# A change to a kernel

A Trainium2 kernel in raw Bass. Each change is traced through the code before it is run; then its result is given, and at the end why.

## The inputs

From the reference program:

~~~python
kernel_name = 'mk_recurrent_d1_jaxref_r8_69c168'
~~~

The reference program's inputs, by name, type and shape:

~~~text
L0_attn_x: float32 [8, 256, 128]
L0_attn_Wq: float32 [128, 128]
L0_attn_Wk: float32 [128, 128]
L0_attn_Wv: float32 [128, 128]
L0_attn_Wp: float32 [128, 128]
L0_attn_bp: float32 [128]
L0_attn_conv_w: float32 [128, 3]
L0_attn_conv_b: float32 [128]
L0_ffn_Wqkv: float32 [6, 128, 3072]
L0_ffn_q_scale: float32 [6, 64]
L0_ffn_k_scale: float32 [6, 64]
L0_ffn_Wo: float32 [6, 1024, 128]
L0_ffn_ln_g: float32 [6, 128]
L0_ffn_ln_b: float32 [6, 128]
L0_ffn_W1: float32 [6, 128, 682]
L0_ffn_b1: float32 [6, 682]
L0_ffn_W2: float32 [6, 341, 128]
L0_ffn_b2: float32 [6, 128]
~~~

## The kernel

This version passes the check below. Parts that the changes do not touch are left out, as marked.

~~~python
from contextlib import ExitStack
import numpy as np
import concourse.bass as bass
from concourse import mybir
F32 = mybir.dt.float32
F32R = mybir.dt.float32r
BF16 = mybir.dt.bfloat16
ALU = mybir.AluOpType
ACT = mybir.ActivationFunctionType
AX = mybir.AxisListType.X
P = 128
BATCHES, TOKENS, DIM = 8, 256, 128
DEPTH, HEADS, HEAD, WINDOW = 6, 16, 64, 32
INNER = HEADS * HEAD
FF = DIM * 4 * 2 // 3
QK_SCALE = 8.0
ALL = BATCHES * TOKENS
TILES = TOKENS // P
OCTET = 8 * HEAD
PAIRS = OCTET // P
CHUNKS = INNER // P
UNITS = 4
STEPS = DEPTH * BATCHES
LAG = 3
SLICES = 8
SLICE = 3 * INNER // SLICES
FF_ROWS = [min(P, FF - P * i) for i in range((FF + P - 1) // P)]
FF_N = len(FF_ROWS)
MASKED = -1.0e30
SHIFTED = TOKENS + 1
PADDED = TOKENS + 2
# ... lines 32 to 35 left out
TWO = 2 * TOKENS
TWOS = BATCHES // 2
TWO_TILES = TWO // P
STATE = DIM + HEADS
def build(nc, x, wq, wk, wv, wp, bp, conv_w, conv_b, wqkv, q_scale, k_scale, wo, ln_g, ln_b, w1, b1, w2,
          rotary, masks, eye, head_block, out):
    with ExitStack() as ctx:
# ... lines 43 to 46 left out
        def sem(name):
            return ctx.enter_context(nc.semaphore(name))
        x_in = sb("x_in", [P, ALL])
        x_run = sb("x_run", [P, BATCHES, PADDED])
        s_out = sb("s_out", [P, ALL])
# ... lines 52 to 55 left out
        w1_sb = sb("w1_sb", [P, 2 * FF])
        w2_sb = sb("w2_sb", [P, FF_N, DIM])
        b1_sb = sb("b1_sb", [P, DEPTH * 2 * FF_N])
# ... lines 59 to 61 left out
        table = sb("table", [P, DEPTH * 4 * TILES * HEAD])
        ident = sb("ident", [P, P])
        ident_b = sb("ident_b", [P, P], BF16)
        mask_b = sb("mask_b", [P, TILES, 512], BF16)
# ... lines 66 to 76 left out
        qk = sb("qk", [P, 2, 2, OCTET])
        qk_rot = sb("qk_rot", [P, 2, 2, OCTET])
        q_t = sb("q_t", [P, 2, OCTET])
        k_t = sb("k_t", [P, 2, PAIRS, WINDOW + TOKENS])
        prob = sb("prob", [P, 2, OCTET])
        p_bd = sb("p_bd", [P, 2, PAIRS * 4, 2, WINDOW])
        row_max = sb("row_max", [P, 2, 8])
# ... lines 84 to 87 left out
        attn_t = sb("attn_t", [P, CHUNKS, PADDED])
# ... lines 89 to 91 left out
        xn = sb("xn", [P, TOKENS])
        ff_a = sb("ff_a", [P, FF_N, TOKENS])
        ff_g = sb("ff_g", [P, FF_N, TOKENS])
        ff_m = sb("ff_m", [P, FF_N, PADDED])
# ... lines 96 to 115 left out
        ps_q, ps_k, ps_v, ps_qs, ps_tk, ps_po, ps_a, ps_f = (
            bank(n) for n in ("ps_q", "ps_k", "ps_v", "ps_qs", "ps_tk", "ps_po", "ps_a", "ps_f"))
        x_loaded = [sem(f"x_loaded_{p}") for p in range(TWOS)]
        eye_loaded, linear_loaded, table_loaded, mask_loaded = (
            sem(n) for n in ("eye_loaded", "linear_loaded", "table_loaded", "mask_loaded"))
        raw_loaded, out_stored = sem("raw_loaded"), sem("out_stored")
        wo_loaded, w1_loaded, w2_loaded = (sem("wo_loaded_0"), sem("wo_loaded_1")), sem("w1_loaded"), sem("w2_loaded")
        bias_loaded, bias_done, bias_ready = sem("bias_loaded"), sem("bias_done"), sem("bias_ready")
        v_shifted = [sem(f"v_shifted_{j}") for j in range(UNITS)]
        memset_done, zeros_ready = sem("memset_done"), sem("zeros_ready")
        consts_ready, table_ready, w_split, w_rounded = sem("consts_ready"), sem("table_ready"), sem("w_split"), sem("w_rounded")
        pre_mean, pre_centered, pre_squared, pre_var, pre_stepped, pre_logged, pre_started, pre_rstd, pre_spread, pre_normed = (
            sem(n) for n in ("pre_mean", "pre_centered", "pre_squared", "pre_var", "pre_stepped", "pre_logged", "pre_started",
                             "pre_rstd", "pre_spread", "pre_normed"))
        lin_q, lin_k, lin_v, lin_state, lin_read, lin_turned, lin_out = (
            sem(n) for n in ("lin_q", "lin_k", "lin_v", "lin_state", "lin_read", "lin_turned", "lin_out"))
        lin_q_neg, lin_k_neg, lin_q_exp, lin_k_exp, lin_v_kept, lin_centre, lin_stored = (
# ... lines 133 to 138 stand in the diff
        tq_done, tk_done, pt_done, s_done, o_done = sem("tq_done"), sem("tk_done"), sem("pt_done"), sem("s_done"), sem("o_done")
        wo_half_done, wo_done, mean_done, var_done, ff1_done, ff2_done = sem("wo_half_done"), sem("wo_done"), sem("mean_done"), sem("var_done"), sem("ff1_done"), sem("ff2_done")
        rstd_done = sem("rstd_done")
        q_squared, k_squared, v_copied, q_turned, k_turned, p_turned, exp_done, attn_copied = (
            sem(n) for n in ("q_squared", "k_squared", "v_copied", "q_turned", "k_turned", "p_turned", "exp_done", "attn_copied"))
        ssq_logged, rn_started, ln_squared, ff1_copied, gelu_done, silu_exp = (
            sem(n) for n in ("ssq_logged", "rn_started", "ln_squared", "ff1_copied", "gelu_done", "silu_exp"))
        q_scaled, k_scaled, ssq_done, ssq_clamped, rn_step, rnorm_done = (
            sem(n) for n in ("q_scaled", "k_scaled", "ssq_done", "ssq_clamped", "rn_step", "rnorm_done"))
        max_done, sub_done, sum_done, inv_done = sem("max_done"), sem("sub_done"), sem("sum_done"), sem("inv_done")
        mid_done, centered, var_ready, xn_ready, ff_mixed, final, final_step = (
            sem(n) for n in ("mid_done", "centered", "var_ready", "xn_ready", "ff_mixed", "final", "final_step"))
        q_added, k_added, q_normed, k_normed, p_normed = (
            sem(n) for n in ("q_added", "k_added", "q_normed", "k_normed", "p_normed"))
        def live(u):
            return not isinstance(u, int) or 0 <= u < UNITS * STEPS
        def live_batch(m):
            return not isinstance(m, int) or 0 <= m < STEPS
# ... lines 157 to 161 left out
        def wait(eng, s, value):
            if not isinstance(value, int) or value > 0:
                eng.wait_ge(s, value)
        def columns(m):
            if isinstance(m, int):
                return slice(m % BATCHES * TOKENS, m % BATCHES * TOKENS + TOKENS)
            return bass.ds(m % BATCHES * TOKENS, TOKENS)
        def two(p):
            return slice(TWO * p, TWO * p + TWO)
        def by_tile(t):
            return t.rearrange("p (t c) -> p t c", c=P)
        def batch_of(m):
            return m % BATCHES if isinstance(m, int) else bass.ds(m % BATCHES, 1)
        def state(m, rows=slice(0, P), cols=slice(0, SHIFTED)):
            if isinstance(m, int):
# ... lines 177 to 182 stand in the diff
        def span(start, size):
            return slice(start, start + size) if isinstance(start, int) else bass.ds(start, size)
        def iterations(eng, body, last_layer_differs=False):
            for n in range(LAG):
                body(n)
            if last_layer_differs:
                with eng.Fori(LAG, (DEPTH - 1) * BATCHES) as n:
                    body(n)
                with eng.Fori((DEPTH - 1) * BATCHES, STEPS - 1) as n:
                    body(n, True)
                body(STEPS - 1)
# ... lines 194 to 209 stand in the diff
            for p in range(TWOS):
                sp.dma_start(x_in[:, two(p)], x[:, two(p)]).then_inc(x_loaded[p], 16)
            sp.dma_start(ident[:], eye).then_inc(eye_loaded, 16)
            for dst, src in ((rot_sb, rotary), (qsc, q_scale.partition_broadcast(P)), (ksc, k_scale.partition_broadcast(P))):
                sp.dma_start(dst, src).then_inc(table_loaded, 16)
            def load_slice(k):
                half = k % 2 * SLICE
                if isinstance(k, int):
# ... lines 218 to 226 left out
            def load_wo(l, h):
                wait(sp, (wo_half_done, wo_done)[h], BATCHES * l)
                cols = slice(h * CHUNKS // 2 * DIM, (h + 1) * CHUNKS // 2 * DIM)
# ... lines 230 to 255 left out
            def body(n, b=3, l=0, slices=True):
                if slices:
                    load_slice(n + SLICES)
                for j in range(UNITS):
                    shift_v(n, j)
                    if b == 0 and j >= 2:
                        load_wo(l, j - 2)
                    if b == 2 and j == 0:
                        load_w1(l)
                    if b == 2 and j == 2:
                        load_w2(l)
# ... lines 267 to 287 left out
        def _(pool):
# ... lines 289 to 319 left out
            def heads(t):
                return t.rearrange("p (h d) -> p h d", d=HEAD)
# ... lines 322 to 333 left out
            def divide(u, s):
                pool.wait_ge(inv_done, u + 1)
                nc.gpsimd.tensor_tensor(heads(prob[:, s, :]), heads(prob[:, s, :]),
                                        row_inv[:, s, :].unsqueeze(2).to_broadcast([P, 8, HEAD]),
                                        ALU.mult).then_inc(p_normed, 1)
            def ff_gate(m):
                pool.wait_ge(gelu_done, m + 1)
                wait(pool, ff2_done, m)
                nc.gpsimd.tensor_tensor(ff_m[:, 0:FF_N - 1, 1:SHIFTED], ff_a[:, 0:FF_N - 1, :], ff_g[:, 0:FF_N - 1, :], ALU.mult)
                rows = slice(0, FF_ROWS[-1])
                nc.gpsimd.tensor_tensor(ff_m[rows, FF_N - 1, 1:SHIFTED], ff_a[rows, FF_N - 1, :], ff_g[rows, FF_N - 1, :],
                                        ALU.mult).then_inc(ff_mixed, 1)
# ... lines 346 to 358 left out
            def body(n, last_layer=False):
                split = n < (DEPTH - 1) * BATCHES if isinstance(n, int) else not last_layer
                for j in range(UNITS):
# ... lines 362 to 366 left out
                    if isinstance(n, int) and u == 0:
                        clear_edges()
                    if j == 1 and live_batch(n - 3):
                        ff_gate(n - 3)
                    if j == 2 and split:
                        wait(pool, v_done, UNITS * n)
                        split_slice(n + SLICES)
                    if j == 3 and live(UNITS * (n + 1)):
# ... lines 375 to 382 stand in the diff
                return nc.tensor.matmul(o, lhs, rhs, start=start, stop=stop, **kw)
            pe.wait_ge(memset_done, 1)
            norm_bank = (ps_qs, ps_tk, ps_po, ps_a)
            def pre_mean_of(p):
                pe.wait_ge(x_loaded[p], 16)
                mm(norm_bank[p][:], mean_w[:], x_in[:, two(p)], True, True).then_inc(pre_mean, 1)
            def pre_var_of(p):
                pe.wait_ge(pre_squared, p + 1)
                for t in range(TWO_TILES):
                    at = TWO_TILES * p + t
                    last = mm(ps_f[:, at:at + 1], squared[:, P * at:P * at + P], mean_w[:, 0:1], True, True)
                last.then_inc(pre_var, 1)
            def pre_spread_of(p):
# ... lines 396 to 398 left out
                for t in range(TWO_TILES):
                    at = TWO_TILES * p + t
                    last = mm(norm_bank[p][:, P * t:P * t + P], rnorm[:, 0, at:at + 1].to_broadcast([P, P]), ident[:], True, True)
                last.then_inc(pre_spread, 1)
            def linear_state(p):
# ... lines 404 to 406 left out
                for t in range(TWO_TILES):
                    b, t = t // TILES, t
                    last = mm(ps_f[:, TOKENS * b:TOKENS * b + STATE], k_feat[:, p % 2, P * t:P * t + P], v_feat[:, p % 2, t, :],
# ... lines 410 to 433 left out
            def linear_turn(p):
                pe.wait_ge(lin_divided, p + 1)
                wait(pe, lin_mixed, p)
                for t in range(TWO_TILES):
                    last = nc.tensor.transpose(ps_tk[:, P * t:P * t + P], read[:, P * t:P * t + P], ident[:])
# ... lines 439 to 464 left out
            pe.wait_ge(consts_ready, 1)
            def turn_qk(u, i, s):
                ps, normed, read, done = ((ps_qs, q_normed, sub_done, tq_done), (ps_tk, k_normed, k_turned, tk_done))[i]
                wait(pe, read, u)
                pe.wait_ge(normed, u + 1)
# ... lines 470 to 480 stand in the diff
                octet, tile = j // 2, j % 2
                if j == 0 and i == 0:
                    pe.wait_ge(xs_ready, n + 1)
                    pe.wait_ge(w_split, n // BATCHES * SLICES + SLICES)
                wait(pe, free, u)
                toks = slice(P * tile, P * tile + P)
                cols = span(n // BATCHES % 2 * (3 * INNER) + i * INNER + octet * OCTET, OCTET)
# ... lines 488 to 498 stand in the diff
                        for odd in range(2):
                            w = 2 * half + odd
# ... lines 501 to 519 stand in the diff
                                      skip_group_check=True)
                last.then_inc(o_done, 1)
            def out_projection(m, h):
                if h == 0:
                    wait(pe, var_ready, m)
                pe.wait_ge(attn_copied, UNITS * m + 2 * h + 2)
                pe.wait_ge(wo_loaded[h], m // BATCHES * 16 + 16)
                for c in range(CHUNKS // 2):
                    c += h * CHUNKS // 2
                    for late in range(2):
                        rows = slice(64 * late, 64 * late + 64)
                        last = mm(ps_a[rows, 0:SHIFTED], wo_sb[:, c, rows], attn_t[:, c, 1 - late:1 - late + SHIFTED],
                                  c == 0, c == CHUNKS - 1, skip_group_check=True)
                last.then_inc((wo_half_done, wo_done)[h], 1)
            def ln_mean(m):
                pe.wait_ge(mid_done, m + 1)
                mm(ps_a[:, 0:TOKENS], mean_w[:], middle(m, slice(0, TOKENS)), True, True).then_inc(mean_done, 1)
            def ln_variance(m):
                pe.wait_ge(ln_squared, m + 1)
                pe.wait_ge(centered, m + 1)
                for t in range(TILES):
                    last = mm(ps_a[:, t:t + 1], lnt[:, 0, P * t:P * t + P], mean_w[:, 0:1], True, True)
                last.then_inc(var_done, 1)
            def ln_spread(n, m):
                pe.wait_ge(rnorm_done, norms_before(n, 1) + 1)
                wait(pe, ff1_copied, FF_N * m)
                for t in range(TILES):
                    last = mm(ps_f[:, P * t:P * t + P], rnorm[:, 1, 16 + t:17 + t].to_broadcast([P, P]), ident[:], True, True)
                last.then_inc(rstd_done, 1)
            def bias_fold():
                pe.wait_ge(bias_loaded, 16 * (DEPTH + 3))
                for l in range(DEPTH):
                    for half in range(2):
                        for i, rows in enumerate(FF_ROWS):
                            at = FF_N * (2 * l + half) + i
                            last = mm(ps_a[0:rows, at:at + 1], w1_early[l][:, FF * half + P * i:FF * half + P * i + rows],
                                      lnb_sb[:, l:l + 1], True, True)
                last.then_inc(bias_done, 1)
            def ff_up(m, i):
                rows = FF_ROWS[i]
                if i == 0:
                    wait(pe, x_ready, BATCHES + m)
                    pe.wait_ge(xn_ready, m + 1)
                    pe.wait_ge(w1_loaded, m // BATCHES * 16 + 16)
                else:
                    pe.wait_ge(ff1_copied, FF_N * m + i)
                mm(ps_f[0:rows, 0:TOKENS], w1_sb[:, P * i:P * i + rows], xn[:], True, True)
# ... lines 567 to 583 stand in the diff
                for j in range(UNITS):
                    u = UNITS * n + j
                    for i, ps, free, done in ((0, ps_q, q_squared, q_done), (1, ps_k, k_squared, k_done)):
                        if live(u):
                            project(n, j, i, ps, free, done)
                        if live(u - 2):
                            turn_qk(u - 2, i, j % 2)
                        if i == 1 and j == 0 and live_batch(n - 2):
# ... lines 592 to 606 left out
                    if live(u - 2):
                        scores(u - 2, (j - 2) % UNITS, j % 2)
                    if j == 1 and live_batch(n - 1):
                        out_projection(n - 1, 0)
                    if j == 0 and live_batch(n - 3):
                        ff_up(n - 3, 2)
                    if j == 2 and live_batch(n - 2):
                        ff_up(n - 2, 0)
                    if j == 3 and live_batch(n - 1):
# ... lines 616 to 622 stand in the diff
            for dst, src in ((wqt, wq), (wkt, wk), (wvt, wv), (block_sb, head_block), (conv_sb, conv_w), (convb_sb, conv_b),
                             (wpt, wp), (bp_sb, bp)):
                act.dma_start(dst, src).then_inc(linear_loaded, 16)
            def pre_square(p):
                act.wait_ge(pre_centered, p + 1)
                nc.scalar.activation(squared[:, two(p)], s_out[:, two(p)], ACT.Square).then_inc(pre_squared, 1)
            def pre_start():
# ... lines 630 to 632 left out
                nc.scalar.activation(rn_0[:, 0, 0:16], ssq_ln[:, 0, 0:16], ACT.Exp, scale=-0.5).then_inc(pre_started, 1)
            def linear_exp(p, ps, turned, e, negative, exped, feat):
                act.wait_ge(turned, p + 1)
                wait(act, feat, p)
                nc.scalar.activation(e, ps[:], ACT.Relu, scale=-1.0).then_inc(negative, 1)
                act.wait_ge(negative, p + 1)
                nc.scalar.activation(e, e, ACT.Exp, scale=-1.0).then_inc(exped, 1)
# ... lines 640 to 649 left out
            def keep_state(p):
                act.wait_ge(pre_normed, p + 1)
                for late in range(2):
                    rows = slice(64 * late, 64 * late + 64)
                    last = nc.scalar.copy(x_run[rows, 2 * p:2 * p + 2, late:late + TOKENS],
# ... lines 655 to 673 left out
            def copy(o, i):
                return nc.scalar.copy(o, i)
# ... lines 676 to 694 left out
            def keep_p(u, s):
                wait(act, o_done, u - 1)
                act.wait_ge(pt_done, u + 1)
                for h in range(2):
                    rows = slice(64 * h, 64 * h + 64)
                    last = copy(p_bd[rows, s, :, h, :], ps_po[rows, :].rearrange("p (g q) -> p g q", q=WINDOW))
                last.then_inc(p_turned, 1)
            def start_norms(n, j):
                c, s = norms_before(n, j), j % 2
                act.wait_ge(ssq_clamped, c + 1)
                nc.scalar.activation(ssq_ln[:, s, :], ssq_c[:, s, :], ACT.Ln).then_inc(ssq_logged, 1)
                act.wait_ge(ssq_logged, c + 1)
                nc.scalar.activation(rn_0[:, s, :], ssq_ln[:, s, :], ACT.Exp, scale=-0.5).then_inc(rn_started, 1)
            def keep_attention(u, m, j):
                octet, tile = j // 2, j % 2
                wait(act, (wo_half_done, wo_done)[octet], m)
                act.wait_ge(o_done, u + 1)
                copy(attn_t[:, PAIRS * octet:PAIRS * octet + PAIRS, 1 + P * tile:1 + P * tile + P],
                     ps_po[:].rearrange("p (c t) -> p c t", t=P)).then_inc(attn_copied, 1)
            def ln_square(m):
                act.wait_ge(centered, m + 1)
                nc.scalar.activation(lnt[:, 0, :], xc[:], ACT.Square).then_inc(ln_squared, 1)
            def ff_copy(m, i):
                rows = FF_ROWS[i]
                act.wait_ge(ff1_done, FF_N * m + i + 1)
                if i == 0:
                    wait(act, ff_mixed, m)
                    act.wait_ge(bias_ready, 1)
                at = m // BATCHES * (2 * FF_N) + i
                nc.scalar.activation(ff_a[0:rows, i, :], ps_f[0:rows, 0:TOKENS], ACT.Identity,
                                     bias=b1_sb[0:rows, span(at, 1)])
                nc.scalar.activation(ff_g[0:rows, i, :], ps_f[0:rows, TOKENS:2 * TOKENS], ACT.Identity,
                                     bias=b1_sb[0:rows, span(at + FF_N, 1)]).then_inc(ff1_copied, 1)
            def gelu(m):
                act.wait_ge(ff1_copied, FF_N * (m + 1))
                nc.scalar.activation(ff_g[:].rearrange("p a b -> p (a b)"),
                                     ff_g[:].rearrange("p a b -> p (a b)"), ACT.Gelu).then_inc(gelu_done, 1)
            def silu_start(b):
# ... lines 733 to 741 stand in the diff
                    if live(u - 2):
                        keep_turned(u - 2, (j - 2) % UNITS, j % 2)
                    if live(u):
                        squares_of(u, 0, j % 2)
                    if j == 0 and live(u - 3):
                        keep_p(u - 3, (j - 3) % 2)
# ... lines 748 to 761 left out
                    if live(u - 2):
                        act.wait_ge(sub_done, u - 1)
                        nc.scalar.activation(prob[:, j % 2, :], prob[:, j % 2, :], ACT.Exp,
                                             scale=QK_SCALE).then_inc(exp_done, 1)
                    if live(u):
                        keep_v(u, n, j)
                    if live(u - 3):
# ... lines 769 to 777 stand in the diff
            V.memset(mean_w[:], 1.0 / P)
            V.memset(v_feat[:, :, :, P:STATE], 1.0)
            V.memset(x_run[64:P, :, 0:1], 0.0)
            V.memset(x_run[0:64, :, TOKENS:SHIFTED], 0.0)
            V.memset(ssq[:], 1.0).then_inc(memset_done, 1)
# ... lines 783 to 786 left out
            def pre_refine():
                var, r0, a, b = (t[:, 0, 0:16] for t in (ssq_c, rn_0, rn_a, rn_b))
                dve.wait_ge(pre_var, TWOS)
                V.tensor_scalar(var, ps_f[:, 0:16], LN_EPS, None, ALU.add).then_inc(pre_stepped, 1)
                dve.wait_ge(pre_started, 1)
                V.scalar_tensor_tensor(out=a, in0=var, scalar=-0.5, in1=r0, op0=ALU.mult, op1=ALU.mult).then_inc(pre_stepped, 1)
                dve.wait_ge(pre_stepped, 2)
                V.tensor_tensor(b, a, r0, ALU.mult).then_inc(pre_stepped, 1)
# ... lines 795 to 859 left out
            def heads(t):
                return t.rearrange("p (h d) -> p h d", d=HEAD)
# ... lines 862 to 883 left out
            def clamp(n, j):
                u, s = UNITS * n + j, j % 2
                if live(u):
                    dve.wait_ge(ssq_done, 2 * u + 2)
                if j == 1 and live_batch(n - 2):
                    dve.wait_ge(var_ready, n - 1)
                V.tensor_scalar(ssq_c[:, s, :], ssq[:, s, :], 1e-24, SQ_SCALE, ALU.max, ALU.mult).then_inc(ssq_clamped, 1)
            def newton_1(n, j):
                s = j % 2
                dve.wait_ge(rn_started, norms_before(n, j) + 1)
                V.scalar_tensor_tensor(out=rn_a[:, s, :], in0=ssq_c[:, s, :], scalar=-0.5, in1=rn_0[:, s, :],
                                       op0=ALU.mult, op1=ALU.mult).then_inc(rn_step, 1)
            def newton_2(n, j):
                s = j % 2
                dve.wait_ge(rn_step, 2 * norms_before(n, j) + 1)
                V.tensor_tensor(rn_b[:, s, :], rn_a[:, s, :], rn_0[:, s, :], ALU.mult).then_inc(rn_step, 1)
            def newton_3(n, j):
                u, s = UNITS * n + j, j % 2
                dve.wait_ge(rn_step, 2 * norms_before(n, j) + 2)
                wait(dve, k_normed, u - 1 if live(u) else UNITS * STEPS)
                V.scalar_tensor_tensor(out=rnorm[:, s, :], in0=rn_b[:, s, :], scalar=1.5, in1=rn_0[:, s, :],
                                       op0=ALU.add, op1=ALU.mult).then_inc(rnorm_done, 1)
# ... lines 906 to 914 left out
            def sums(u, s):
                dve.wait_ge(exp_done, u + 1)
                V.tensor_reduce(row_sum[:, s, :], heads(prob[:, s, :]), AX, ALU.add).then_inc(sum_done, 1)
                dve.wait_ge(sum_done, u + 1)
                wait(dve, p_normed, u - 1)
                V.reciprocal(row_inv[:, s, :], row_sum[:, s, :]).then_inc(inv_done, 1)
            def after_attention(m):
                dve.wait_ge(wo_done, m + 1)
                V.tensor_tensor(middle(m), state(m), ps_a[:, 0:SHIFTED], ALU.add).then_inc(mid_done, 1)
            def ln_center(m):
                dve.wait_ge(mean_done, m + 1)
                dve.wait_ge(mid_done, m + 1)
                V.tensor_tensor(xc[:], middle(m, slice(0, TOKENS)), ps_a[:, 0:TOKENS], ALU.subtract).then_inc(centered, 1)
            def ln_var(m):
                dve.wait_ge(var_done, m + 1)
                V.tensor_scalar(ssq[:, 1, 16:NORMS], ps_a[:, 0:TILES], LN_EPS, 1.0 / SQ_SCALE, ALU.add, ALU.mult
                                ).then_inc(var_ready, 1)
            def ln_normalise(m):
                dve.wait_ge(rstd_done, m + 1)
                dve.wait_ge(centered, m + 1)
                wait(dve, ff1_done, FF_N * m)
                V.scalar_tensor_tensor(out=xn[:], in0=ps_f[:, 0:TOKENS], scalar=g_sb[:, span(m // BATCHES, 1)], in1=xc[:],
                                       op0=ALU.mult, op1=ALU.mult).then_inc(xn_ready, 1)
            def after_ff(m):
                dve.wait_ge(ff2_done, m + 1)
                dve.wait_ge(mid_done, m + 1)
                V.tensor_tensor(state(m), middle(m), ps_f[:, 0:SHIFTED], ALU.add).then_inc(x_ready, 1)
            def bias_add():
                dve.wait_ge(bias_done, 1)
                sums = ps_a[:, 0:DEPTH * 2 * FF_N].rearrange("p (a i) -> p a i", i=FF_N)
                given, folded = (t[:].rearrange("p (a i) -> p a i", i=FF_N) for t in (b1_all, b1_sb))
                V.tensor_tensor(folded[:, :, 0:FF_N - 1], given[:, :, 0:FF_N - 1], sums[:, :, 0:FF_N - 1], ALU.add)
# ... lines 947 to 968 stand in the diff
                    if live(u):
                        rotate(n, j, 0)
                    if j == 2 and live_batch(n - 2):
                        ln_normalise(n - 2)
                    if live(u):
                        rotate(n, j, 1)
                    if j == 0 and live_batch(n - 2):
# ... lines 976 to 992 left out
                    if j == 3 and live_batch(n - 1):
                        after_attention(n - 1)
                    if live(u - 2):
                        less_max(u - 2, j % 2)
                    if j != 3 and normed(n, j):
                        newton_2(n, j)
                        newton_3(n, j)
                    if live(u - 2):
# ... lines 1001 to 1011 stand in the diff
    inv_freq = f(1.0) / np.power(f(10000.0), half / f(HEAD))
    t = np.arange(TOKENS, dtype=f)
    freqs = t[:, None] * inv_freq[None, :]
    base = (half + f(0.4 * HEAD)) / f(1.4 * HEAD)
    power = (t - f(TOKENS // 2)) / f(WINDOW // 2)
    scale = np.power(base[None, :], power[:, None])
    cos, sin = np.cos(freqs), np.sin(freqs)
    both = []
# ... lines 1020 to 1027 left out
    seen = np.concatenate([k >= q, k <= q], 1)
# ... lines 1029 to 1040 left out
    for i, rows in enumerate(FF_ROWS):
# ... lines 1042 to 1067 left out
~~~

## The check

Each version is built for the chip and then run in the instruction-level simulator with its race detector on. The run must end, and the outputs must be finite and agree with the reference within bounds. A version can fail by a data race, a semaphore race, a deadlock, NaN or inf, wrong values, a read of memory that it has not written, or a refusal by the build. The simulator fills memory that was never written with NaN and refuses most reads of bytes that still belong to an earlier tile.

## Change 1, to the kernel above

~~~diff
--- before.py
+++ after.py
@@ -133,6 +133,7 @@
             sem(n) for n in ("lin_q_neg", "lin_k_neg", "lin_q_exp", "lin_k_exp", "lin_v_kept", "lin_centre", "lin_stored"))
         lin_conv, lin_masked, lin_q_feat, lin_k_feat, lin_den, lin_divided, lin_mixed = (
             sem(n) for n in ("lin_conv", "lin_masked", "lin_q_feat", "lin_k_feat", "lin_den", "lin_divided", "lin_mixed"))
+        silu_plain, silu_scaled, silu_inverted, silu_product = sem("silu_plain"), sem("silu_scaled"), sem("silu_inverted"), sem("silu_product")
         pool_passed = sem("pool_passed")
         x_ready, xs_rounded, xs_ready = sem("x_ready"), sem("xs_rounded"), sem("xs_ready")
         q_done, k_done, v_done = sem("q_done"), sem("k_done"), sem("v_done")
@@ -177,6 +178,8 @@
                 return x_run[rows, m % BATCHES, cols]
             return x_run[rows, bass.ds(m % BATCHES, 1), cols].rearrange("p a b -> p (a b)")
         def middle(m, cols=slice(0, SHIFTED)):
+            if isinstance(m, int) and m == STEPS - 1:
+                return mid_last[:, cols]
             if isinstance(m, int):
                 return x_mid[:, m % 2, cols]
             return x_mid[:, bass.ds(m % 2, 1), cols].rearrange("p a b -> p (a b)")
@@ -194,16 +197,14 @@
             else:
                 with eng.Fori(LAG, STEPS) as n:
                     body(n)
-            for n in range(STEPS, STEPS + LAG):
-                body(n)
         silu_e = squares[:].rearrange("p a b -> p (a b)")
-        def silu_at(n, j):
-            if not isinstance(n, int) or n < STEPS:
-                return []
-            slot = UNITS * (n - STEPS) + j
-            if 1 <= slot < BATCHES:
-                return [slot - 1]
-            return [BATCHES - 1] if slot == UNITS * (LAG - 1) + 2 else []
+        END = UNITS * STEPS
+        LAST = STEPS - 1
+        spare = qk_rot[:].rearrange("p a b c -> p (a b c)")
+        mid_last = table[:, ALL:ALL + PADDED]
+        plain = table[:, 0:ALL]
+        ff_a2 = spare[:, 0:FF_N * TOKENS].rearrange("p (a b) -> p a b", b=TOKENS)
+        ff_g2 = spare[:, OCTET * 2:OCTET * 2 + FF_N * TOKENS].rearrange("p (a b) -> p a b", b=TOKENS)
         block = ctx.enter_context(nc.Block())
         @block.sync
         def _(sp):
@@ -375,8 +376,49 @@
                         round_x(n + 1)
                     if live(u):
                         normalise(u, j % 2)
+            def silu_scale(b):
+                c = columns(b)
+                pool.wait_ge(silu_plain, b + 1)
+                nc.gpsimd.tensor_tensor(s_out[:, c], s_out[:, c], plain[:, c], ALU.mult).then_inc(silu_scaled, 1)
+            def silu_finish(b):
+                c = columns(b)
+                pool.wait_ge(silu_scaled, b + 1)
+                pool.wait_ge(silu_inverted, b + 1)
+                nc.gpsimd.tensor_tensor(s_out[:, c], s_out[:, c], silu_e[:, c], ALU.mult).then_inc(silu_product, 1)
+                pool.wait_ge(silu_product, b + 1)
+                nc.gpsimd.tensor_tensor(s_out[:, c], s_out[:, c], x_in[:, c], ALU.add).then_inc(final, 1)
+            def gate_spare(m):
+                pool.wait_ge(gelu_done, m + 1)
+                pool.wait_ge(ff2_done, m)
+                nc.gpsimd.tensor_tensor(ff_m[:, 0:FF_N - 1, 1:SHIFTED], ff_a2[:, 0:FF_N - 1, :], ff_g2[:, 0:FF_N - 1, :], ALU.mult)
+                rows = slice(0, FF_ROWS[-1])
+                nc.gpsimd.tensor_tensor(ff_m[rows, FF_N - 1, 1:SHIFTED], ff_a2[rows, FF_N - 1, :], ff_g2[rows, FF_N - 1, :],
+                                        ALU.mult).then_inc(ff_mixed, 1)
+            def drain():
+                divide(END - 3, 1)
+                silu_scale(0)
+                silu_scale(1)
+                divide(END - 2, 0)
+                divide(END - 1, 1)
+                silu_scale(2)
+                silu_finish(0)
+                ff_gate(LAST - 2)
+                silu_finish(1)
+                silu_scale(3)
+                silu_scale(4)
+                gate_spare(LAST - 1)
+                silu_finish(2)
+                silu_scale(5)
+                silu_finish(3)
+                silu_scale(6)
+                silu_finish(4)
+                ff_gate(LAST)
+                silu_finish(5)
+                silu_finish(6)
+                silu_scale(7)
             round_x(0)
             iterations(pool, body, last_layer_differs=True)
+            drain()
         @block.tensor
         def _(pe):
             def mm(o, lhs, rhs, start, stop, **kw):
@@ -470,11 +512,12 @@
                 for c in range(PAIRS):
                     last = nc.tensor.transpose(ps[:, P * c:P * c + P], qk[:, s, i, P * c:P * c + P], ident[:])
                 last.then_inc(done, 1)
-            def turn_p(u, s):
-                wait(pe, attn_copied, u)
+            def turn_p(u, s, ps=ps_po):
+                if ps is ps_po:
+                    wait(pe, attn_copied, u)
                 pe.wait_ge(p_normed, u + 1)
                 for c in range(PAIRS):
-                    last = nc.tensor.transpose(ps_po[:, P * c:P * c + P], prob[:, s, P * c:P * c + P], ident[:])
+                    last = nc.tensor.transpose(ps[:, P * c:P * c + P], prob[:, s, P * c:P * c + P], ident[:])
                 last.then_inc(pt_done, 1)
             def project(n, j, i, ps, free, done):
                 u = UNITS * n + j
@@ -488,11 +531,11 @@
                 mm(ps[:], xs_hi[:, toks], w_hi[:, cols], True, False)
                 mm(ps[:], xs_hi[:, toks], w_lo[:, cols], False, False)
                 mm(ps[:], xs_lo[:, toks], w_hi[:, cols], False, True).then_inc(done, 1)
-            def scores(u, j, s):
+            def scores(u, j, s, ps=ps_qs):
                 octet, tile = j // 2, j % 2
                 pe.wait_ge(q_turned, u + 1)
                 pe.wait_ge(k_turned, u + 1)
-                mm(ps_qs[:], ident_b[:], mask_b[:, tile, :], True, True)
+                mm(ps[:], ident_b[:], mask_b[:, tile, :], True, True)
                 for c in range(PAIRS):
                     for half in range(2):
                         g = 2 * c + half
@@ -501,19 +544,19 @@
                             for head in range(2):
                                 rows = slice(64 * head, 64 * head + 64)
                                 at = 64 * odd + WINDOW * head
-                                last = mm(ps_qs[at:at + WINDOW, 64 * g:64 * g + 64],
+                                last = mm(ps[at:at + WINDOW, 64 * g:64 * g + 64],
                                           q_t[rows, s, P * c + WINDOW * w:P * c + WINDOW * w + WINDOW],
                                           k_t[rows, octet, c, WINDOW * (4 * tile + w):WINDOW * (4 * tile + w) + 64],
                                           False, True, skip_group_check=True)
                 last.then_inc(s_done, 1)
-            def values(u, n, j, s):
+            def values(u, n, j, s, ps=ps_po):
                 pe.wait_ge(p_turned, u + 1)
                 pe.wait_ge(v_shifted[j], (n + 1) * (32 if j % 2 else 16))
                 for c in range(PAIRS):
                     for odd in range(2):
                         for head in range(2):
                             v = v_own if odd else v_back
-                            o = ps_po[64 * head:64 * head + 64, P * c:P * c + P].rearrange(
+                            o = ps[64 * head:64 * head + 64, P * c:P * c + P].rearrange(
                                 "p (h o q) -> p h o q", h=2, o=2)[:, :, odd, :]
                             last = mm(o, v[:, j, 64 * (2 * c + head):64 * (2 * c + head) + 64],
                                       p_bd[:, s, 4 * c + 2 * odd + head].rearrange("p a b -> p (a b)"), True, True,
@@ -567,17 +610,16 @@
                 mm(ps_f[0:rows, TOKENS:2 * TOKENS], w1_sb[:, FF + P * i:FF + P * i + rows], xn[:], True, True
                    ).then_inc(ff1_done, 1)
             def ff_down(m):
-                if live_batch(m + 1):
-                    pe.wait_ge(xn_ready, m + 2)
-                else:
-                    pe.wait_ge(ff1_copied, FF_N * (m + 1))
+                pe.wait_ge(xn_ready, m + 2)
+                down_into(ps_f, m)
+            def down_into(ps, m):
                 pe.wait_ge(ff_mixed, m + 1)
                 pe.wait_ge(w2_loaded, m // BATCHES * 16 + 16)
                 for i, rows in enumerate(FF_ROWS):
                     rows += i == FF_N - 1
                     for late in range(2):
                         to = slice(64 * late, 64 * late + 64)
-                        last = mm(ps_f[to, 0:SHIFTED], w2_sb[0:rows, i, to], ff_m[0:rows, i, 1 - late:1 - late + SHIFTED],
+                        last = mm(ps[to, 0:SHIFTED], w2_sb[0:rows, i, to], ff_m[0:rows, i, 1 - late:1 - late + SHIFTED],
                                   i == 0, i == FF_N - 1, skip_group_check=True)
                 last.then_inc(ff2_done, 1)
             def body(n):
@@ -616,7 +658,59 @@
                         out_projection(n - 1, 1)
                     if live(u - 3):
                         values(u - 3, n if j >= 3 else n - 1, (j - 3) % UNITS, (j - 3) % 2)
+            def turn_into(ps, u, i, s):
+                pe.wait_ge((q_normed, k_normed)[i], u + 1)
+                for c in range(PAIRS):
+                    last = nc.tensor.transpose(ps[:, P * c:P * c + P], qk[:, s, i, P * c:P * c + P], ident[:])
+                last.then_inc((tq_done, tk_done)[i], 1)
+            def up_into(ps, m, i):
+                rows = FF_ROWS[i]
+                pe.wait_ge(xn_ready, m + 1)
+                mm(ps[0:rows, 0:TOKENS], w1_sb[:, P * i:P * i + rows], xn[:], True, True)
+                mm(ps[0:rows, TOKENS:2 * TOKENS], w1_sb[:, FF + P * i:FF + P * i + rows], xn[:], True, True
+                   ).then_inc(ff1_done, 1)
+            def drain():
+                a, b, c = END - 3, END - 2, END - 1
+                pe.wait_ge(q_scaled, END)
+                turn_into(ps_q, b, 0, 0)
+                pe.wait_ge(k_turned, b)
+                turn_into(ps_tk, b, 1, 0)
+                pe.wait_ge(k_scaled, END)
+                turn_into(ps_k, c, 0, 1)
+                pe.wait_ge(v_copied, END)
+                turn_into(ps_v, c, 1, 1)
+                ln_mean(LAST - 1)
+                pe.wait_ge(sub_done, b)
+                scores(b, 2, 0)
+                ff_up(LAST - 2, 2)
+                turn_p(a, 1)
+                scores(c, 3, 1, ps_q)
+                ln_variance(LAST - 1)
+                values(a, LAST, 1, 1)
+                turn_p(b, 0, ps_tk)
+                turn_p(c, 1, ps_v)
+                out_projection(LAST, 0)
+                pe.wait_ge(attn_copied, b)
+                values(b, LAST, 2, 0)
+                ln_spread(STEPS, LAST - 1)
+                values(c, LAST, 3, 1, ps_tk)
+                up_into(ps_k, LAST - 1, 0)
+                pe.wait_ge(sub_done, b + 1)
+                up_into(ps_qs, LAST - 1, 1)
+                up_into(ps_f, LAST - 1, 2)
+                out_projection(LAST, 1)
+                pe.wait_ge(sub_done, END)
+                down_into(ps_q, LAST - 2)
+                ln_mean(LAST)
+                ln_variance(LAST)
+                down_into(ps_v, LAST - 1)
+                ln_spread(STEPS + 1, LAST)
+                up_into(ps_k, LAST, 0)
+                up_into(ps_qs, LAST, 1)
+                up_into(ps_po, LAST, 2)
+                down_into(ps_f, LAST)
             iterations(pe, body)
+            drain()
         @block.scalar
         def _(act):
             nc.scalar.preload_act_table_set("natural_log_exp_and_others")
@@ -733,9 +827,10 @@
                 act.wait_ge(x_ready, STEPS + b + 1)
                 for late in range(2):
                     rows = slice(64 * late, 64 * late + 64)
-                    last = nc.scalar.activation(silu_e[rows, columns(b)], state(b, rows, slice(late, late + TOKENS)),
-                                                ACT.Exp, scale=-1.0)
-                last.then_inc(silu_exp, 1)
+                    last = nc.scalar.copy(plain[rows, columns(b)], state(b, rows, slice(late, late + TOKENS)))
+                last.then_inc(silu_plain, 1)
+                act.wait_ge(silu_plain, b + 1)
+                nc.scalar.activation(silu_e[:, columns(b)], plain[:, columns(b)], ACT.Exp, scale=-1.0).then_inc(silu_exp, 1)
             def body(n):
                 for j in range(UNITS):
                     u = UNITS * n + j
@@ -769,9 +864,87 @@
                         keep_attention(u - 3, n if j >= 3 else n - 1, (j - 3) % UNITS)
                     if j == 0 and live_batch(n - 3):
                         gelu(n - 3)
-                    for b in silu_at(n, j):
-                        silu_start(b)
+            def keep_p_from(ps, u, s):
+                act.wait_ge(pt_done, u + 1)
+                for h in range(2):
+                    rows = slice(64 * h, 64 * h + 64)
+                    last = copy(p_bd[rows, s, :, h, :], ps[rows, :].rearrange("p (g q) -> p g q", q=WINDOW))
+                last.then_inc(p_turned, 1)
+            def attention_from(ps, u, tile):
+                act.wait_ge(o_done, u + 1)
+                copy(attn_t[:, PAIRS:2 * PAIRS, 1 + P * tile:1 + P * tile + P],
+                     ps[:].rearrange("p (c t) -> p c t", t=P)).then_inc(attn_copied, 1)
+            def turned_q_from(ps, u, s):
+                act.wait_ge(tq_done, u + 1)
+                copy(q_t[:, s, :], ps[:]).then_inc(q_turned, 1)
+            def turned_k_from(ps, u, tile):
+                act.wait_ge(tk_done, u + 1)
+                copy(k_t[:, 1, :, WINDOW + P * tile:WINDOW + P * tile + P],
+                     ps[:].rearrange("p (c t) -> p c t", t=P)).then_inc(k_turned, 1)
+            def softmax_exp(u, s):
+                act.wait_ge(sub_done, u + 1)
+                nc.scalar.activation(prob[:, s, :], prob[:, s, :], ACT.Exp, scale=QK_SCALE).then_inc(exp_done, 1)
+            def up_from(ps, m, i, to_a, to_g):
+                rows = FF_ROWS[i]
+                act.wait_ge(ff1_done, FF_N * m + i + 1)
+                at = m // BATCHES * (2 * FF_N) + i
+                nc.scalar.activation(to_a[0:rows, i, :], ps[0:rows, 0:TOKENS], ACT.Identity, bias=b1_sb[0:rows, at:at + 1])
+                nc.scalar.activation(to_g[0:rows, i, :], ps[0:rows, TOKENS:2 * TOKENS], ACT.Identity,
+                                     bias=b1_sb[0:rows, at + FF_N:at + FF_N + 1]).then_inc(ff1_copied, 1)
+            def gelu_spare(m):
+                act.wait_ge(ff1_copied, FF_N * (m + 1))
+                for i, rows in enumerate(FF_ROWS):
+                    last = nc.scalar.activation(ff_g2[0:rows, i, :], ff_g2[0:rows, i, :], ACT.Gelu)
+                last.then_inc(gelu_done, 1)
+            def drain():
+                a, b, c = END - 3, END - 2, END - 1
+                act.wait_ge(s_done, a)
+                turned_q_from(ps_q, b, 0)
+                turned_k_from(ps_tk, b, 0)
+                act.wait_ge(s_done, b)
+                turned_q_from(ps_k, c, 1)
+                turned_k_from(ps_v, c, 1)
+                ff_copy(LAST - 2, 2)
+                keep_p(a, 1)
+                act.wait_ge(ssq_done, 2 * END)
+                silu_start(0)
+                softmax_exp(b, 0)
+                ln_square(LAST - 1)
+                softmax_exp(c, 1)
+                keep_attention(a, LAST, 1)
+                silu_start(1)
+                act.wait_ge(o_done, a)
+                keep_p_from(ps_tk, b, 0)
+                start_norms(STEPS, 1)
+                act.wait_ge(o_done, b)
+                keep_p_from(ps_v, c, 1)
+                attention_from(ps_po, b, 0)
+                silu_start(2)
+                silu_start(3)
+                attention_from(ps_tk, c, 1)
+                nc.scalar.preload_act_table_set("gelu_and_others")
+                gelu(LAST - 2)
+                act.wait_ge(k_added, END)
+                up_from(ps_k, LAST - 1, 0, ff_a2, ff_g2)
+                up_from(ps_qs, LAST - 1, 1, ff_a2, ff_g2)
+                up_from(ps_f, LAST - 1, 2, ff_a2, ff_g2)
+                gelu_spare(LAST - 1)
+                nc.scalar.preload_act_table_set("natural_log_exp_and_others")
+                ln_square(LAST)
+                start_norms(STEPS + 1, 1)
+                silu_start(4)
+                silu_start(5)
+                nc.scalar.preload_act_table_set("gelu_and_others")
+                act.wait_ge(ff_mixed, LAST - 1)
+                up_from(ps_k, LAST, 0, ff_a, ff_g)
+                up_from(ps_qs, LAST, 1, ff_a, ff_g)
+                up_from(ps_po, LAST, 2, ff_a, ff_g)
+                gelu(LAST)
+                nc.scalar.preload_act_table_set("natural_log_exp_and_others")
+                silu_start(6)
+                silu_start(7)
             iterations(act, body)
+            drain()
         @block.vector
         def _(dve):
             V = nc.vector
@@ -947,22 +1120,65 @@
                 rows = slice(0, FF_ROWS[-1])
                 V.tensor_tensor(folded[rows, :, FF_N - 1:FF_N], given[rows, :, FF_N - 1:FF_N], sums[rows, :, FF_N - 1:FF_N],
                                 ALU.add).then_inc(bias_ready, 1)
-            def silu(b):
-                c = columns(b)
-                e = silu_e[:, c]
+            def silu_invert(b):
+                e = silu_e[:, columns(b)]
                 dve.wait_ge(silu_exp, b + 1)
                 V.tensor_scalar(e, e, 1.0, None, ALU.add).then_inc(final_step, 1)
-                dve.wait_ge(final_step, 4 * b + 1)
-                V.reciprocal(e, e).then_inc(final_step, 1)
-                dve.wait_ge(final_step, 4 * b + 2)
-                for late in range(2):
-                    rows = slice(64 * late, 64 * late + 64)
-                    last = V.tensor_tensor(e[rows, :], e[rows, :], state(b, rows, slice(late, late + TOKENS)), ALU.mult)
-                last.then_inc(final_step, 1)
-                dve.wait_ge(final_step, 4 * b + 3)
-                V.tensor_tensor(e, e, s_out[:, c], ALU.mult).then_inc(final_step, 1)
-                dve.wait_ge(final_step, 4 * b + 4)
-                V.tensor_tensor(s_out[:, c], e, x_in[:, c], ALU.add).then_inc(final, 1)
+                dve.wait_ge(final_step, b + 1)
+                V.reciprocal(e, e).then_inc(silu_inverted, 1)
+            def silu_last(b):
+                c = columns(b)
+                dve.wait_ge(silu_inverted, b + 1)
+                dve.wait_ge(silu_scaled, b + 1)
+                V.tensor_tensor(s_out[:, c], s_out[:, c], silu_e[:, c], ALU.mult).then_inc(final_step, 1)
+                dve.wait_ge(final_step, b + 2)
+                dve.wait_ge(final, b)
+                V.tensor_tensor(s_out[:, c], s_out[:, c], x_in[:, c], ALU.add).then_inc(final, 1)
+            def max_from(ps, u, s):
+                dve.wait_ge(s_done, u + 1)
+                V.tensor_reduce(row_max[:, s, :], heads(ps[:]), AX, ALU.max).then_inc(max_done, 1)
+                dve.wait_ge(max_done, u + 1)
+                dve.wait_ge(pt_done, u - 1)
+                V.tensor_tensor(heads(prob[:, s, :]), heads(ps[:]),
+                                row_max[:, s, :].unsqueeze(2).to_broadcast([P, 8, HEAD]),
+                                ALU.subtract).then_inc(sub_done, 1)
+            def ff_from(ps, m):
+                dve.wait_ge(ff2_done, m + 1)
+                dve.wait_ge(mid_done, m + 1)
+                V.tensor_tensor(state(m), middle(m), ps[:, 0:SHIFTED], ALU.add).then_inc(x_ready, 1)
+            def drain():
+                a, b, c = END - 3, END - 2, END - 1
+                max_from(ps_qs, b, 0)
+                ln_center(LAST - 1)
+                max_from(ps_q, c, 1)
+                sums(b, 0)
+                sums(c, 1)
+                ln_var(LAST - 1)
+                clamp(STEPS, 1)
+                silu_invert(0)
+                newton_1(STEPS, 1)
+                newton_2(STEPS, 1)
+                newton_3(STEPS, 1)
+                silu_invert(1)
+                ln_normalise(LAST - 1)
+                silu_invert(2)
+                after_attention(LAST)
+                ff_from(ps_q, LAST - 2)
+                ln_center(LAST)
+                silu_invert(3)
+                ln_var(LAST)
+                clamp(STEPS + 1, 1)
+                newton_1(STEPS + 1, 1)
+                newton_2(STEPS + 1, 1)
+                newton_3(STEPS + 1, 1)
+                ff_from(ps_v, LAST - 1)
+                ln_normalise(LAST)
+                silu_invert(4)
+                silu_invert(5)
+                ff_from(ps_f, LAST)
+                silu_invert(6)
+                silu_invert(7)
+                silu_last(7)
             def body(n):
                 for j in range(UNITS):
                     u = UNITS * n + j
@@ -1001,11 +1217,10 @@
                         sums(u - 2, j % 2)
                     if isinstance(n, int) and n == 0 and j == 0:
                         bias_add()
-                    for b in silu_at(n, j):
-                        silu(b)
             dve.wait_ge(zeros_ready, 1)
             dve.wait_ge(table_ready, 1)
             iterations(dve, body)
+            drain()
 def rotary_tables():
     f = np.float32
     half = np.arange(0, HEAD, 2, dtype=f)
~~~

### Trace

1. Hunks in order. (a) New semaphores silu_plain, silu_scaled, silu_inverted and silu_product. (b) `middle` sends batch STEPS-1 to `mid_last`. (c) The shared tail of `iterations` goes; `plain` and `mid_last` alias `table`, and `ff_a2` and `ff_g2` alias `qk_rot`. (d) GpSimd drain with `silu_scale`, `silu_finish`, `gate_spare`. (e) `turn_p`, `scores`, `values` and `ff_down` get a bank argument. (f) PE drain over all eight banks. (g) ScalarE: `silu_start` copies to `plain`, then Exp; drain. (h) VectorE: SiLU split into `silu_invert` and `silu_last`; drain.

2. Sizes. STEPS=48, END=192, LAST=47, a=189, b=190, c=191. FF=341, so rows are 128, 128, 85 and FF_N=3. `table` has 6*4*2*64=3072 columns: `plain` takes 0..2047 and `mid_last` 2048..2305. `qk_rot` has 2048: `ff_a2` takes 0..767, `ff_g2` 1024..1791. All fit without overlap.

3. Is an alias overwritten while its old owner is still read? ScalarE reaches `silu_start(0)` after `turned_q_from(ps_k, c, 1)`, which needs tq_done 192; PE raised that after `pe.wait_ge(k_scaled, END)` and q_normed 192. The rotary work feeding those has therefore run. `qk_rot` is taken after `act.wait_ge(k_added, END)`. The rotation body is left out, but these are its end signals. `squares` is taken after ssq_done 384, the count `clamp` uses for unit 191.

4. Is ps_q free at `turn_into(ps_q, b, 0, 0)`? `project` used q_squared as its free signal, while the drain waits q_scaled 192. Who covers the ScalarE square of unit 191? PE's last body trip ran `values(188)`, waiting p_turned 189. Unit 188's `keep_p` stands after `squares_of(u, 0)` where j==0; its j==3 place is left out. If it is placed likewise, ScalarE's FIFO puts that square earlier. For ps_k the answer is direct: q_normed 192 needs rnorm of 191, hence ssq_done 384 and both squares. The ps_q case rests partly on an unseen line.

5. Other banks. ps_tk takes b's k after k_turned 190, and ps_v after v_copied 192. `scores(b)` into ps_qs waits sub_done 190, so a's scores are consumed. `scores(c)` into ps_q waits q_turned 192, and ScalarE had emptied b's q before it. `turn_p(b, 0, ps_tk)` and `turn_p(c, 1, ps_v)` follow k_turned 192. `values(b)` into ps_po follows attn_copied 190. `values(c)` into ps_tk waits p_turned 192, after b's copy. `up_into(ps_k)` is covered by q_turned 192, `up_into(ps_qs)` by sub_done 191, `down_into(ps_q)` by sub_done 192.

6. Late banks. `ln_spread(STEPS + 1, LAST)` waits ff1_copied 141, so the three LAST-1 up banks are read out before reuse. ps_po is emptied before `up_into(ps_po, LAST, 2)`, because `out_projection(LAST, 1)` waited attn_copied 192. ps_f for `down_into(ps_f, LAST)` follows xn_ready 48, raised by the reader of the spread. ps_a: `out_projection(LAST, 0)` waits var_ready 47, and `ln_mean(LAST)` waits mid_done 48.

7. SBUF slots. p_bd slot 1 is rewritten for c after `act.wait_ge(o_done, b)`, meaning values(a) finished; slot 0 after o_done 189. prob slot 1 is rewritten by `max_from(c)` after pt_done 190, meaning turn_p(a). q_t slots wait s_done 189 and 190. x_mid: batches 45 and 47 share slot 1, and 45's is still needed by `ff_from(ps_q, LAST-2)` after `after_attention(LAST)`. `mid_last` removes that collision. ff_a for LAST waits ff_mixed 46, the gate of batch 45. ff_m is rewritten after ff2_done 46 and 47. xn for LAST waits ff1_done 141.

8. Does any read touch unwritten bytes? `gelu_spare` works on `ff_g2[0:rows, i, :]`, and `gate_spare` on 85 rows of the last piece, so the stale rows of `qk_rot` stay unread. `mid_last` gets 257 columns from `after_attention`; its readers take at most 257. `plain` is filled in two 64-row halves before Exp, with silu_plain waited.

9. Counts. x_ready reaches 8+m+1, so `silu_start(b)` waits 49+b, the update of batch 40+b. final_step: eight inverts give 8 and `silu_last(7)` raises 9, the value it waits for with b+2. final: GpSimd raises 1..7 in order, then VectorE waits 7 and makes 8; two engines increment, but in order. silu_scaled reaches 8 before `silu_last` passes.

10. Deadlock, first half. GpSimd `divide(a)` needs sums(a), from the body. PE turn_p(a) follows, then ScalarE `keep_p(a)`. PE `scores(c)` and `ln_variance(46)` need VectorE `max_from(b)` and `ln_center(46)`, both first. `silu_scale(1)` needs `silu_start(1)`, after `keep_attention(a)`, which needs values(a); that does not need divide(b). So divide(b) and divide(c) follow. Of GpSimd's drain, VectorE sums(c) needs only p_normed 190.

11. Second half. `silu_invert(2)` needs `silu_start(2)`, after values(b), which needs var_ready 47 and p_turned 191, not xn. `gate_spare(46)` sits behind `silu_scale(4)`, needing `silu_start(4)`; ScalarE reaches it after `start_norms(STEPS + 1, 1)`. That needs ln_variance(47), which PE issues before `down_into(ps_v, LAST - 1)`. `ff_gate(47)` sits behind `silu_scale(6)`, needing x_ready 55 from `ff_from(ps_v)`, and `silu_finish(4)`, needing `silu_invert(4)`, ahead of `ff_from(ps_f, LAST)`. No cycle appears.

12. Values and legality. The old result was silu times s_out plus x_in; the new product is only reordered. GpSimd operands are all SBUF; the bank arguments reach only PE, ScalarE and VectorE, which the Trainium skill's PSUM page allows. VectorE instructions read at most one PSUM tensor, as `max_from` and `ff_from` show.

13. Same-engine reads after writes: the Trainium skill's VectorE page warns that the automatic per-op DRAIN does not protect them. The drain waits final_step before the reciprocal and before the last add, silu_plain before Exp, silu_product before the GpSimd add. ln_var to clamp has var_ready 47 and 48 through `live_batch(n - 2)`, and newton waits rn_step.

14. Weighing. No certain fault was found. The riskiest new access is the transpose into ps_q, closed by `pe.wait_ge(q_scaled, END)` together with values(188)'s wait on p_turned, partly unseen. Left-out bodies leave a small chance of a race. The forecast is a pass.

Verdict before the run: it passes the check (chance of passing: 80 in 100).

### Result

The version passed the check. It also gave the right result on a Trainium2 chip.

## Why change 1 passed

A near version failed with a data race:

~~~text
RaceCondition: Serialization hazard (Pool instruction with Q7 core 4 reading SBUF partitions 64-79 then Pool instruction with Q7 core 0 reading SBUF partitions 64-79): the earlier instruction is Pool instruction #1276 and engine Pool is only synchronized with Pool instructions through #1273 when the current instruction issues; two Q7 cores both reading, or both writing, the same 16 SBUF partitions at the same time can corrupt data and hang the Pool engine (seen on trn2 hardware). Make the Pool engine wait for the earlier instruction's completion before it issues the current one.
Earlier instruction:
[cut]
~~~

From that version to this one (the hunks that bear on the fault; one other is left out):

~~~diff
--- before.py
+++ after.py
@@ -134,5 +134,5 @@
         lin_conv, lin_masked, lin_q_feat, lin_k_feat, lin_den, lin_divided, lin_mixed = (
             sem(n) for n in ("lin_conv", "lin_masked", "lin_q_feat", "lin_k_feat", "lin_den", "lin_divided", "lin_mixed"))
-        silu_scaled, silu_inverted, silu_product = sem("silu_scaled"), sem("silu_inverted"), sem("silu_product")
+        silu_plain, silu_scaled, silu_inverted, silu_product = sem("silu_plain"), sem("silu_scaled"), sem("silu_inverted"), sem("silu_product")
         pool_passed = sem("pool_passed")
         x_ready, xs_rounded, xs_ready = sem("x_ready"), sem("xs_rounded"), sem("xs_ready")
@@ -200,4 +202,6 @@
         LAST = STEPS - 1
         spare = qk_rot[:].rearrange("p a b c -> p (a b c)")
+        mid_last = table[:, ALL:ALL + PADDED]
+        plain = table[:, 0:ALL]
         ff_a2 = spare[:, 0:FF_N * TOKENS].rearrange("p (a b) -> p a b", b=TOKENS)
         ff_g2 = spare[:, OCTET * 2:OCTET * 2 + FF_N * TOKENS].rearrange("p (a b) -> p a b", b=TOKENS)
@@ -374,10 +378,7 @@
                         normalise(u, j % 2)
             def silu_scale(b):
-                pool.wait_ge(x_ready, STEPS + b + 1)
-                for late in range(2):
-                    rows = slice(64 * late, 64 * late + 64)
-                    last = nc.gpsimd.tensor_tensor(s_out[rows, columns(b)], s_out[rows, columns(b)],
-                                                   state(b, rows, slice(late, late + TOKENS)), ALU.mult)
-                last.then_inc(silu_scaled, 1)
+                c = columns(b)
+                pool.wait_ge(silu_plain, b + 1)
+                nc.gpsimd.tensor_tensor(s_out[:, c], s_out[:, c], plain[:, c], ALU.mult).then_inc(silu_scaled, 1)
             def silu_finish(b):
                 c = columns(b)
@@ -827,7 +828,8 @@
                 for late in range(2):
                     rows = slice(64 * late, 64 * late + 64)
-                    last = nc.scalar.activation(silu_e[rows, columns(b)], state(b, rows, slice(late, late + TOKENS)),
-                                                ACT.Exp, scale=-1.0)
-                last.then_inc(silu_exp, 1)
+                    last = nc.scalar.copy(plain[rows, columns(b)], state(b, rows, slice(late, late + TOKENS)))
+                last.then_inc(silu_plain, 1)
+                act.wait_ge(silu_plain, b + 1)
+                nc.scalar.activation(silu_e[:, columns(b)], plain[:, columns(b)], ACT.Exp, scale=-1.0).then_inc(silu_exp, 1)
             def body(n):
                 for j in range(UNITS):
~~~

The place most easily broken is the GpSimd SiLU product. In the near version `silu_scale` issued two instructions per batch, one on `rows = slice(64 * late, 64 * late + 64)` with `late` 0 and one with `late` 1. By the settled rule, a Pool instruction's Q7 cores are counted from its operand's start partition, so an operand starting at partition 64 has core 0 on partitions 64-79. A full-height instruction has core 4 there. The message names exactly that pair, core 4 and then core 0, both reading partitions 64-79, with Pool synchronized only through #1273 while the earlier instruction is #1276. The later one is the `late` = 1 half of `silu_scale`, the only Pool instruction in the printed hunks that starts at partition 64, and the repair removes it; the earlier is likely a full-height product in front of it, such as `divide`.

In its drain this version keeps every partition on one core: `nc.gpsimd.tensor_tensor(s_out[:, c], s_out[:, c], plain[:, c], ALU.mult)` starts at partition 0. The split by halves now stands on ScalarE alone, in `nc.scalar.copy(plain[rows, columns(b)], ...)`, and `pool.wait_ge(silu_plain, b + 1)` orders the copy before the product. The Pool instructions printed in the drain start at partition 0, the 85-row last gate included.

The trace in hindsight. The forecast was right, but no step asked which Q7 core serves which partitions. Step 8 met `plain` "filled in two 64-row halves" only as a question of unwritten bytes, and step 12 checked GpSimd operands only for being in SBUF. Step 5 is loose: "q_turned 192" for `up_into(ps_k)` stands on no PE wait beside it; it reaches PE through `scores(c, 3, 1, ps_q)`, so the closing holds. Step 1 is wrong that `ff_down` gets a bank argument: the bank goes to the new `down_into(ps, m)`, which `ff_down` calls. Step 10 is wrong that `scores(c)` needs `max_from(b)` and `ln_center(46)`: it waits only for q_turned 192 and k_turned 192, and no PE wait in front of it needs either; only `ln_variance(46)` does. That slip adds a dependence and hides no cycle. Step 4 rested partly on left-out lines, as it said, and step 3 on the left-out rotary body; the pass settles both in the simulator, and the chip run gave the right result. Step 7's `mid_last` reasoning recounts correctly: 45 % 2 and 47 % 2 are both 1.

To carry over. When work moves to GpSimd, check the start partition of each operand against neighbouring Pool instructions: where both read or both write, one starting at partition 64 beside one that starts at 0 and reaches past partition 63 puts two Q7 cores on the same partitions unless a completion wait or an explicit drain separates them.
